# Ordering the dense phase's PSUM banks after the edge-list transposes in a two-layer GNN kernel

A Trainium2 kernel in raw Bass, reviewed for correctness before it was run.

## The reference

~~~python
import numpy as np
import jax
import jax.numpy as jnp
def _softmax(x, axis=-1):
    return jax.nn.softmax(x, axis=axis)
def _gelu(x):
    return jax.nn.gelu(x, approximate=True)
def _silu(x):
    return jax.nn.silu(x)
def _sigmoid(x):
    return jax.nn.sigmoid(x)
def _layernorm(x, axis=-1, eps=1e-05):
    m = jnp.mean(x, axis=axis, keepdims=True)
    v = jnp.var(x, axis=axis, keepdims=True)
    return (x - m) / jnp.sqrt(v + eps)
def _scatter_add(tgt, idx, src, axis=0):
    return tgt.at[idx].add(src)
def _segment_sum(src, seg, n):
    return jax.ops.segment_sum(src, seg, n)
kernel_name = 'mk_gnn_preln_d2_gnn_r8_03b80a'
def setup_inputs(seed: int=0):
    np.random.seed(seed)
    _w = jnp.asarray
    def _rec_inputs():
        import jax
        import jax.numpy as jnp
        _gk = jax.random.key(seed)
        x = -0.0003713 + 1 * jax.random.normal(jax.random.fold_in(_gk, 1), (6250, 256), jnp.float32)
        src = jax.random.randint(jax.random.fold_in(_gk, 2), (200000,), 0, 6250, jnp.int32)
        dst = jnp.minimum((6250 * jax.random.uniform(jax.random.fold_in(_gk, 3), (200000,)) ** 2.0).astype(jnp.int32), 49999)
        _o = jnp.argsort(dst, stable=True)
        src = src[_o]
        dst = dst[_o]
        edge_attr_16 = 0.000196303 + 1.00016 * jax.random.normal(jax.random.fold_in(_gk, 11), (200000, 16), jnp.float32)
        edge_type_8 = jax.random.randint(jax.random.fold_in(_gk, 13), (200000,), 0, 8, jnp.int32)
        return (x, src, dst, edge_attr_16, edge_type_8)
    x, src, dst, edge_attr_16, edge_type_8 = _rec_inputs()
    def _L0_gnn_setup():
        import jax, jax.numpy as jnp
        import numpy as np
        N_NODES = 6250
        key = jax.random.key(seed)
        ks = jax.random.split(key, 6)
        d_in, d_out = (256, 256)
        n_edges = 200000
        x = jax.random.normal(ks[0], (N_NODES, d_in), dtype=jnp.float32)
        edge_index = jax.random.randint(ks[1], (2, n_edges), 0, N_NODES, dtype=jnp.int64)
        edge_attr = jax.random.normal(ks[2], (n_edges, 16), dtype=jnp.float32)
        W1 = jax.random.normal(ks[3], (d_in, d_out), dtype=jnp.float32) * (1.0 / np.sqrt(d_in))
        b1 = jnp.zeros((d_out,), dtype=jnp.float32)
        W2 = jax.random.normal(ks[4], (d_out, d_out), dtype=jnp.float32) * (1.0 / np.sqrt(d_out))
        b2 = jnp.zeros((d_out,), dtype=jnp.float32)
        eps = jnp.zeros((1,), dtype=jnp.float32)
        return {'x': x, 'edge_index': edge_index, 'edge_attr': edge_attr, 'W1': W1, 'b1': b1, 'W2': W2, 'b2': b2, 'eps': eps}
    _L0_gnn_all = _L0_gnn_setup()
    _L0_gnn_in = {k: v for k, v in _L0_gnn_all.items() if k in ('W1', 'b1', 'W2', 'b2', 'eps')}
    del _L0_gnn_all
    def _L1_gnn_setup():
        import jax, jax.numpy as jnp
        import numpy as np
        N_NODES = 6250
        N_EDGES = 100000
        IN_FEAT = 256
        OUT_FEAT = 256
        NUM_RELS = 8
        ALPHA = 0.5
        key = jax.random.key(seed)
        k1, k2, k3, k4, k5, k6 = jax.random.split(key, 6)
        x = jax.random.normal(k1, (N_NODES, IN_FEAT), dtype=jnp.float32)
        edge_index = jax.random.randint(k2, (2, N_EDGES), 0, N_NODES, dtype=jnp.int64)
        edge_type = jax.random.randint(k3, (N_EDGES,), 0, NUM_RELS, dtype=jnp.int64)
        gain = float(np.sqrt(2.0))
        lim_w = gain * float(np.sqrt(6.0 / (IN_FEAT + OUT_FEAT)))
        weight = jax.random.uniform(k4, (NUM_RELS, IN_FEAT, OUT_FEAT), dtype=jnp.float32, minval=-lim_w, maxval=lim_w)
        loop_weight = jax.random.uniform(k5, (IN_FEAT, OUT_FEAT), dtype=jnp.float32, minval=-lim_w, maxval=lim_w)
        h_bias = jnp.zeros((OUT_FEAT,), dtype=jnp.float32)
        return {'edge_index': edge_index, 'x': x, 'edge_type': edge_type, 'weight': weight, 'h_bias': h_bias, 'loop_weight': loop_weight}
    _L1_gnn_all = _L1_gnn_setup()
    _L1_gnn_in = {k: v for k, v in _L1_gnn_all.items() if k in ('weight', 'h_bias', 'loop_weight')}
    del _L1_gnn_all
    return {'x': x, 'src': src, 'dst': dst, 'edge_attr_16': edge_attr_16, 'edge_type_8': edge_type_8, 'L0_gnn_W1': _L0_gnn_in['W1'], 'L0_gnn_b1': _L0_gnn_in['b1'], 'L0_gnn_W2': _L0_gnn_in['W2'], 'L0_gnn_b2': _L0_gnn_in['b2'], 'L0_gnn_eps': _L0_gnn_in['eps'], 'L1_gnn_weight': _L1_gnn_in['weight'], 'L1_gnn_h_bias': _L1_gnn_in['h_bias'], 'L1_gnn_loop_weight': _L1_gnn_in['loop_weight']}
def reference(x, src, dst, edge_attr_16, edge_type_8, L0_gnn_W1, L0_gnn_b1, L0_gnn_W2, L0_gnn_b2, L0_gnn_eps, L1_gnn_weight, L1_gnn_h_bias, L1_gnn_loop_weight):
    import jax
    import jax.numpy as jnp
    def _L0_gnn_ref(x, edge_index, edge_attr, W1, b1, W2, b2, eps):
        import jax, jax.numpy as jnp
        import numpy as np
        N_NODES = 6250
        src, dst = (edge_index[0], edge_index[1])
        agg = jax.ops.segment_sum(x[src], dst, num_segments=N_NODES)
        h = (1.0 + eps[0]) * x + agg
        h = jax.nn.relu(h @ W1 + b1)
        out = h @ W2 + b2
        return out
    def _L1_gnn_ref(edge_index, x, edge_type, weight, h_bias, loop_weight):
        import jax, jax.numpy as jnp
        import numpy as np
        N_NODES = 6250
        N_EDGES = 100000
        IN_FEAT = 256
        OUT_FEAT = 256
        NUM_RELS = 8
        ALPHA = 0.5
        num_nodes = x.shape[0]
        src, dst = (edge_index[0], edge_index[1])
        hx = jnp.einsum('ni,rio->rno', x, weight)
        msg = hx[edge_type, src]
        agg = jax.ops.segment_sum(msg, dst, num_segments=num_nodes)
        node_repr = agg * jnp.asarray(ALPHA, x.dtype) ** 0.5
        node_repr = node_repr + h_bias
        loop_message = x @ loop_weight
        node_repr = node_repr + loop_message * jnp.asarray(1.0 - ALPHA, x.dtype) ** 0.5
        return node_repr
    edge_index = jnp.stack([src, dst])
    h = jnp.maximum(_layernorm(x, axis=-1), 0.0)
    x = x + _L0_gnn_ref(h, edge_index, edge_attr_16, L0_gnn_W1, L0_gnn_b1, L0_gnn_W2, L0_gnn_b2, L0_gnn_eps)
    h = jnp.maximum(_layernorm(x, axis=-1), 0.0)
    x = x + _L1_gnn_ref(edge_index, h, edge_type_8, L1_gnn_weight, L1_gnn_h_bias, L1_gnn_loop_weight)
    return x
_drawn_inputs = setup_inputs
def setup_inputs(seed=0):
    import zlib
    import numpy as np
    out = dict(_drawn_inputs(seed))
    spreads = {'L0_gnn_b1': (0.0, 0.8), 'L0_gnn_b2': (0.0, 0.753), 'L1_gnn_h_bias': (0.0, 0.8)}
    factors = {}
    for name, (base, spread) in spreads.items():
        noise = np.random.default_rng([zlib.crc32(name.encode()), seed]).standard_normal(out[name].shape)
        drawn = base * np.exp(spread * noise) if base else spread * noise
        out[name] = jnp.asarray(drawn.astype(out[name].dtype))
    for name, factor in factors.items():
        out[name] = (out[name] * factor).astype(out[name].dtype)
    return out
~~~

## The kernel before

This version failed with a data race:

~~~text
PsumBankConflict: PSUM bank conflict (core 0): PE WRITE(psum) and the earlier Activation READ(psum) both use PSUM bank 4, partitions 0-31, and nothing orders them: the earlier instruction is Activation instruction #84 and engine PE is only synchronized with Activation instructions through #83. Two engines may not access one 2048-byte PSUM bank within the same 32-partition quadrant at the same time, reads included and whether or not their bytes overlap (here partitions 0-127 on Activation and 0-127 on PE): the bank is one single-ported RAM per partition and the hardware does not arbitrate. On trn2 the NEFF runs to completion and NRT reports TRAINIUM_NC_ERROR_TYPE_PSUM_COLLISION (NRT_EXEC_COMPLETED_WITH_ERR, code 1004), a colliding read can return corrupted data and a colliding Activation or DVE write is mostly dropped; measured for every pairing of a PE write, an Activation read or write and a DVE read or write in one block, clean across quadrants and across banks. Order the two with a semaphore wait, or put them on different banks. (neuron-cc's scheduler fences such pairs, in a pass concourse does not run; Tile serializes the accesses to each PSUM bank.)
Prior Instruction I-714 : ACT TensorCopy wait:S[s_listT]>=9 out=[dt.int32@idx_all_set+1568:[[3136, 128], [1, 4], [8, 98]]] in=[dt.float32@psum_set+2048:[[4096, 128], [1, 392]]]  update:S[s_listC]++1
[cut]
~~~

~~~python
import concourse.bass as bass
from concourse import mybir
from contextlib import ExitStack
F32 = mybir.dt.float32
I32 = mybir.dt.int32
ALU = mybir.AluOpType
ACT = mybir.ActivationFunctionType
AX = mybir.AxisListType
def later(n, least):
    return not isinstance(n, int) or n >= least
def gnn_program(nc, x, src, dst, edge_type, W1, b1, W2, b2, eps, Wrel, rel_bias, Wloop, out):
    N, D = x.shape
    E, = src.shape
    R = Wrel.shape[0]
    P = 128
    C = D // P
    KT = 8
    GE = KT * P
    NG = -(-E // GE)
    TAIL = E - (NG - 1) * GE
    TAIL_P = TAIL // KT
    NB = 2
    GB = NG // NB
    SLOTS = 4
    ROUNDS = NG // SLOTS
    W = P
    NT = -(-N // P)
    LAST = (NT - 1) * P
    LEFT = N - LAST
    SPLIT = LEFT // 16 * 16
    EARLY = NT - 1
    ACC = N + W
    ST = 4
    SETS = (NT - 1) // ST
    XS = 4
    TURNS = SETS // XS
    FREE_BANKS = 2
    NCONST = 8
    PLAN = 6
    MSG_BANK = (5, 6, 7, 5)
    PAD_P = (GB - 1) // 32 * 32
    NOWHERE = 1 << 14
    HALF = 0.5 ** 0.5
    LN_EPS = 1e-5
    NCH = R * D // 512
    RC = 512 // D
    assert NG == NB * GB and NG == SLOTS * ROUNDS and TAIL % KT == 0 and (NT - 1) % (XS * ST) == 0
    assert NOWHERE > N + W and NCH == 4 and C == 2
    h0_rows = nc.dram_tensor("h0_rows", (N, D), F32, kind="Internal").ap()
    msg_rows = nc.dram_tensor("msg_rows", (NT * P, R * D), F32, kind="Internal").ap()
    msg_table = msg_rows.rearrange("n (r d) -> (n r) d", r=R)
    rest_rows = nc.dram_tensor("rest_rows", (NT * P, D), F32, kind="Internal").ap()
    with ExitStack() as ctx:
        def sb(name, shape, dt=F32):
            return ctx.enter_context(nc.sbuf_tensor(name, shape, dt))
        def sem(name):
            return ctx.enter_context(nc.semaphore(name))
        sums = sb("sums", [P, C, ACC])
        rows = sb("rows", [P, SLOTS, KT, D])
        onehot = sb("onehot", [P, 2, KT, W])
        idx_all = sb("idx_all", [P, 2, NG, KT], I32)
        idx = sb("idx", [P, SLOTS, KT], I32)
        ready = sb("ready", [1, NG])
        ready_i = sb("ready_i", [1, NG], I32)
        done_f = sb("done_f", [1, NG + 1])
        tile_i = sb("tile_i", [1, NG + 1], I32)
        turn_i = sb("turn_i", [1, NG], I32)
        ones = sb("ones", [1, NG])
        steps_back = sb("steps_back", [P, NG])
        zeros = sb("zeros", [P, C, P])
        dst_all = sb("dst_all", [P, NG, KT])
        local = sb("local", [P, NG + 1, KT])
        base_f = sb("base_f", [P, NG])
        base_i = sb("base_i", [P, NG], I32)
        check = sb("check", [P, 4])
        in_windows = sb("in_windows", [P, 1], I32)
        iota_i = sb("iota_i", [P, W], I32)
        iota_w = sb("iota_w", [P, W])
        window = sb("window", [P, W])
        part_i = sb("part_i", [P, 1], I32)
        part_f = sb("part_f", [P, 1])
        ident = sb("ident", [P, P])
        first = sb("first", [P, P])
        w1 = sb("w1", [P, C, D])
        w2 = sb("w2", [P, C, D])
        wrel = sb("wrel", [P, C, R, D])
        wloop = sb("wloop", [P, C, D])
        b1_c = sb("b1_c", [P, C])
        b2_r = sb("b2_r", [P, D])
        bias_r = sb("bias_r", [P, D])
        eps1 = sb("eps1", [P, 1])
        lneps = sb("lneps", [P, 1])
        xin = sb("xin", [P, XS, ST, D])
        h_out = sb("h_out", [P, 2, ST, D])
        stats = sb("stats", [P, 2, ST, 6])
        meanvar = sb("meanvar", [P, 2, ST, 2])
        std = sb("std", [P, 2, ST])
        rstd = sb("rstd", [P, 2, ST])
        shift = sb("shift", [P, 2, ST])
        hidden = sb("hidden", [P, C, P])
        x1 = sb("x1", [P, D])
        h1t = sb("h1t", [P, C, P])
        msg = sb("msg", [P, R * D])
        turned = sb("turned", [P, C, P])
        x_in = sb("x_in", [P, D])
        x_b2 = sb("x_b2", [P, D])
        x1_bias = sb("x1_bias", [P, D])
        rest = sb("rest", [P, D])
        h1 = sb("h1", [P, D])
        out_sb = sb("out_sb", [P, D])
        room = [wrel[:, 0], wrel[:, 1], msg[:].rearrange("p (r d) -> p r d", r=R),
                onehot[:].rearrange("p q k w -> p (q k w)").rearrange("p (r d) -> p r d", r=R)]
        def as_blocks(ap):
            return ap[0:GB].rearrange("p r d -> p (r d)").rearrange("p (b e) -> p b e", b=NB)
        raws = src_raw, type_raw, dst_raw = [as_blocks(room[n].bitcast(I32)) for n in range(3)]
        src_f, src_scaled, to_msg_f, dst_f = (as_blocks(room[n]) for n in (3, 0, 1, 2))
        psum = ctx.enter_context(nc.psum_tensor("psum", [P, 8, 512], F32))
        bank = [psum[:, n] for n in range(8)]
        s_pad = sem("s_pad")
        s_lists = sem("s_lists")
        s_float = sem("s_float")
        s_const = sem("s_const")
        s_iota = sem("s_iota")
        s_ident = sem("s_ident")
        s_weights = sem("s_weights")
        s_eps_in = sem("s_eps_in")
        s_eps = sem("s_eps")
        s_listT = sem("s_listT")
        s_listC = sem("s_listC")
        s_base = sem("s_base")
        s_base_c = sem("s_base_c")
        s_local = sem("s_local")
        s_viol = sem("s_viol")
        s_max = sem("s_max")
        s_maxT = sem("s_maxT")
        s_flag = sem("s_flag")
        s_xin = [sem(f"s_xin{n}") for n in range(XS)]
        s_stats = sem("s_stats")
        s_mv = sem("s_mv")
        s_std = sem("s_std")
        s_rstd = sem("s_rstd")
        s_shift = sem("s_shift")
        s_h0 = sem("s_h0")
        s_h0t = sem("s_h0t")
        s_self = [sem(f"s_self{n}") for n in range(C)]
        s_h0st = [sem(f"s_h0st{n}") for n in range(2)]
        s_free = [sem(f"s_free{n}") for n in range(SLOTS)]
        s_idx = [sem(f"s_idx{n}") for n in range(SLOTS)]
        s_rows = [sem(f"s_rows{n}") for n in range(SLOTS)]
        s_onehot = sem("s_onehot")
        s_group = sem("s_group")
        s_added = sem("s_added")
        s_window = sem("s_window")
        s_sums = sem("s_sums")
        s_plan = sem("s_plan")
        s_x = sem("s_x")
        s_y1 = sem("s_y1")
        s_hid = sem("s_hid")
        s_zero = sem("s_zero")
        s_y2 = sem("s_y2")
        s_xb = sem("s_xb")
        s_x1 = sem("s_x1")
        s_x1b = sem("s_x1b")
        s_stats3 = sem("s_stats3")
        s_mv3 = sem("s_mv3")
        s_std3 = sem("s_std3")
        s_rstd3 = sem("s_rstd3")
        s_shift3 = sem("s_shift3")
        s_h1 = sem("s_h1")
        s_h1tp = sem("s_h1tp")
        s_h1t = sem("s_h1t")
        s_msg = [sem(f"s_msg{n}") for n in range(NCH)]
        s_msgc = [sem(f"s_msgc{n}") for n in range(NCH)]
        s_loop = sem("s_loop")
        s_rest = sem("s_rest")
        s_msgst = sem("s_msgst")
        s_restst = sem("s_restst")
        s_rin = sem("s_rin")
        s_fin = sem("s_fin")
        s_fint = sem("s_fint")
        s_out = sem("s_out")
        s_outst = sem("s_outst")
        s_pass = {e: sem(f"s_pass_{e}") for e in ("pool", "act", "dve")}
        set_rows = "(t p) d -> p t d"
        block = ctx.enter_context(nc.Block())
        def set_of(rows_ap, n):
            return rows_ap[bass.ds(n * ST * P, ST * P), :].rearrange(set_rows, p=P)
        @block.sync
        def _(sp):
            for n in range(XS):
                sp.dma_start(xin[:, n], set_of(x, n)).then_inc(s_xin[n], 16)
            sp.dma_start(eps1[:], eps.partition_broadcast(P)).then_inc(s_eps_in, 16)
            sp.wait_ge(s_pad, 1)
            for raw, flat in zip(raws, (src, edge_type, dst)):
                g = 0
                for b, m in ((0, GB), (1, GB - 2), (1, 1)):
                    p0 = g - GB * b
                    sp.dma_start(raw[p0:p0 + m, b, :],
                                 flat[g * GE:(g + m) * GE].rearrange("(g e) -> g e", e=GE)).then_inc(s_lists, 16)
                    g += m
                sp.dma_start(raw[GB - 1:GB, 1, 0:TAIL],
                             flat[(NG - 1) * GE:E].rearrange("(g e) -> g e", g=1)).then_inc(s_lists, 16)
            def h0_set(n, s):
                sp.wait_ge(s_h0, n + 1)
                if isinstance(n, int) and n == SETS:
                    for a, z in ((0, SPLIT), (SPLIT, LEFT)):
                        sp.dma_start(h0_rows[LAST + a:LAST + z, :], h_out[a:z, s % 2, 0]).then_inc(s_h0st[s % 2], 16)
                else:
                    sp.dma_start(set_of(h0_rows, n), h_out[:, s % 2]).then_inc(s_h0st[s % 2], 16)
            with sp.Fori(0, TURNS - 1) as i:
                for s in range(XS):
                    h0_set(XS * i + s, s)
                    sp.dma_start(xin[:, s], set_of(x, XS * i + s + XS)).then_inc(s_xin[s], 16)
            h0_set(SETS - XS, 0)
            sp.dma_start(xin[0:LEFT, 0, 0], x[LAST:N, :]).then_inc(s_xin[0], 16)
            for s in range(1, XS + 1):
                h0_set(SETS - XS + s, s)
            def feed(layer):
                with sp.Fori(0, ROUNDS) as i:
                    for b in range(SLOTS):
                        sp.wait_ge(s_free[b], i + (layer * ROUNDS + 1))
                        sp.dma_start(idx[:, b], idx_all[:, layer, bass.ds(SLOTS * i + b, 1), :].rearrange(
                            "p g k -> p (g k)")).then_inc(s_idx[b], 16)
            sp.wait_ge(s_listC, 4)
            feed(0)
            sp.wait_ge(s_listC, 12)
            feed(1)
        @block.gpsimd
        def _(pool):
            nc.gpsimd.iota(iota_i[:], pattern=[[1, W]], base=0, channel_multiplier=0)
            nc.gpsimd.iota(part_i[:], pattern=[[0, 1]], base=0, channel_multiplier=1).then_inc(s_const, 1)
            pool.wait_ge(s_lists, 16 * 12)
            nc.gpsimd.tensor_copy(src_f, src_raw).then_inc(s_float, 1)
            nc.gpsimd.tensor_copy(dst_f, dst_raw).then_inc(s_float, 1)
            pool.wait_ge(s_float, 1)
            nc.gpsimd.tensor_scalar(src_scaled, src_f, float(R), None, ALU.mult).then_inc(s_float, 1)
            nc.gpsimd.tensor_copy(to_msg_f, type_raw).then_inc(s_float, 1)
            pool.wait_ge(s_float, 4)
            nc.gpsimd.tensor_tensor(to_msg_f, to_msg_f, src_scaled, ALU.add).then_inc(s_float, 1)
            def gather(layer, table):
                with pool.Fori(0, ROUNDS) as i:
                    for b in range(SLOTS):
                        pool.wait_ge(s_idx[b], 16 * i + 16 * (layer * ROUNDS + 1))
                        pool.sem_inc(s_pass["pool"], 1)
                        for k in range(KT):
                            pool.indirect_dma_start(
                                out=rows[:, b, k], out_offset=None, in_=table,
                                in_offset=bass.IndirectOffsetOnAxis(ap=idx[:, b, k:k + 1], axis=0),
                            ).then_inc(s_rows[b], 16)
            pool.wait_ge(s_h0st[0], 16 * (SETS // 2 + 2))
            pool.wait_ge(s_h0st[1], 16 * (SETS // 2))
            gather(0, h0_rows)
            pool.wait_ge(s_msgst, 16 * NT)
            gather(1, msg_table)
        @block.scalar
        def _(act):
            def std_set(n, s, tiles):
                act.wait_ge(s_mv, n + 1)
                nc.scalar.activation(std[:, s % 2, 0:tiles], meanvar[:, s % 2, 0:tiles, 1], ACT.Sqrt,
                                     bias=lneps[:]).then_inc(s_std, 1)
            def self_set(n, s, tiles):
                act.wait_ge(s_h0t, n + 1)
                act.sem_inc(s_pass["act"], 1)
                nc.scalar.activation(sums[:, 1, bass.ds(n * (ST * P), tiles * P)],
                                     bank[2 * (s % 2) + 1][:, 0:tiles * P], ACT.Copy, scale=eps1[:]
                                     ).then_inc(s_self[1], 1)
            def h0_set(n, s, stores, tiles):
                act.wait_ge(s_shift, n + 1)
                if later(n, 2):
                    act.wait_ge(s_h0t, n - 1)
                    act.wait_ge(s_h0st[s % 2], 16 * stores)
                for t in range(tiles):
                    last = nc.scalar.activation(h_out[:, s % 2, t], xin[:, s, t], ACT.Relu,
                                                bias=shift[:, s % 2, t:t + 1], scale=rstd[:, s % 2, t:t + 1])
                last.then_inc(s_h0, 1)
            def set_step(n, s, stores, tiles):
                std_set(n, s, tiles)
                if later(n, 1):
                    self_set(n - 1, s - 1, ST)
                h0_set(n, s, stores, tiles)
            act.wait_ge(s_eps, 1)
            for s in range(XS):
                set_step(s, s, s // 2, ST)
            with act.Fori(1, TURNS) as i:
                for s in range(XS):
                    set_step(XS * i + s, s, XS // 2 * i + s // 2, ST)
            set_step(SETS, 0, SETS // 2, 1)
            self_set(SETS, 0, 1)
            for n in range(3 * NB * 2):
                a, b, h = n // (NB * 2), n // 2 % NB, n % 2
                act.wait_ge(s_listT, n + 1)
                to = (idx_all[:, 0], dst_all[:], idx_all[:, 1])[a]
                nc.scalar.copy(to[:, b * GB:(b + 1) * GB, 4 * h:4 * h + 4].rearrange("p g k -> p k g"),
                               bank[4 + n % 4][:, 0:4 * GB].rearrange("p (k g) -> p k g", k=4)
                               ).then_inc(s_listC, 1)
            for to, of in ((b2_r[:], b2.partition_broadcast(P)),
                           (bias_r[:], rel_bias.partition_broadcast(P)),
                           (w1[:], W1.rearrange("(k p) d -> p k d", p=P)),
                           (w2[:], W2.rearrange("(k p) d -> p k d", p=P)),
                           (wloop[:], Wloop.rearrange("(k p) d -> p k d", p=P)),
                           (wrel[:, 0], Wrel[:, 0:P].rearrange("r p d -> p r d")),
                           (wrel[:, 1], Wrel[:, P:D].rearrange("r p d -> p r d"))):
                act.dma_start(to, of).then_inc(s_weights, 16)
            act.dma_start(b1_c[:], b1.rearrange("(o p) -> p o", p=P), allow_slow_non_contiguous=True
                          ).then_inc(s_weights, 16)
            act.wait_ge(s_weights, 16 * NCONST)
            act.wait_ge(s_plan, PLAN)
            early = act.value_load(tile_i[0:1, NG:NG + 1], min_val=0, max_val=EARLY)
            act.dma_start(x_in[:], x[0:P, :]).then_inc(s_x, 16)
            def tile_of(rows_ap, j):
                return rows_ap[bass.ds(j * P, P), :]
            def messages(j, n):
                act.wait_ge(s_msg[n], j + 1)
                nc.scalar.copy(msg[:, 512 * n:512 * (n + 1)], bank[MSG_BANK[n]]).then_inc(s_msgc[n], 1)
            def dense(j, g, done):
                act.wait_ge(s_y1, j + 1)
                for o in range(C):
                    last = nc.scalar.activation(hidden[:, o], bank[4][:, o * P:(o + 1) * P], ACT.Relu,
                                                bias=b1_c[:, o:o + 1])
                last.then_inc(s_hid, 1)
                nc.scalar.copy(sums[:, :, bass.ds(j * P, P)], zeros[:]).then_inc(s_zero, 1)
                act.wait_ge(s_mv3, j + 1)
                nc.scalar.activation(std[:, 0, 0:1], meanvar[:, 0, 0, 1:2], ACT.Sqrt,
                                     bias=lneps[:]).then_inc(s_std3, 1)
                act.wait_ge(s_xb, j + 1)
                act.sem_inc(s_pass["act"], 1)
                with act.If(j < NT - 2):
                    act.dma_start(x_in[:], tile_of(x, nc.s_assert_within(
                        j + 1, 1, NT - 2))).then_inc(s_x, 16)
                with act.Else():
                    act.dma_start(x_in[0:LEFT], x[LAST:N, :]).then_inc(s_x, 16)
                act.wait_ge(s_shift3, j + 1)
                nc.scalar.activation(h1[:], x1[:], ACT.Relu, bias=shift[:, 0, 0:1], scale=rstd[:, 0, 0:1]
                                     ).then_inc(s_h1, 1)
                act.wait_ge(s_h1tp, j + 1)
                nc.scalar.copy(h1t[:], bank[4][:, 0:C * P].rearrange("p (c n) -> p c n", c=C)
                               ).then_inc(s_h1t, 1)
                act.wait_ge(s_msgst, 16 * j)
                messages(j, 0)
                messages(j, 2)
                for n in range(NCH):
                    act.wait_ge(s_msgc[n], j + 1)
                act.dma_start(tile_of(msg_rows, j), msg[:]).then_inc(s_msgst, 16)
                act.wait_ge(s_rest, j + 1)
                act.dma_start(tile_of(rest_rows, j), rest[:]).then_inc(s_restst, 16)
            def finish(j, g, done):
                if g is not None:
                    act.wait_ge(s_added, g + (done + FREE_BANKS))
                act.sem_inc(s_pass["act"], 1)
                nc.scalar.copy(turned[:], sums[:, :, bass.ds(j * P, P)]).then_inc(s_fin, 1)
                act.wait_ge(s_out, j + 1)
                act.sem_inc(s_pass["act"], 1)
                with act.If(j < NT - 1):
                    whole = nc.s_assert_within(j, 0, NT - 2)
                    act.dma_start(tile_of(out, whole), out_sb[:]).then_inc(s_outst, 16)
                    act.dma_start(rest[:], tile_of(rest_rows, whole + 1)).then_inc(s_rin, 16)
                with act.Else():
                    for a, z in ((0, SPLIT), (SPLIT, LEFT)):
                        act.dma_start(out[LAST + a:LAST + z, :], out_sb[a:z]).then_inc(s_outst, 16)
            def tiles(layer, work):
                with act.Fori(0, ROUNDS) as i:
                    for b in range(SLOTS):
                        g = SLOTS * i + b
                        turn = act.value_load(turn_i[0:1, bass.ds(g, 1)], min_val=0, max_val=1)
                        with act.If(turn == 1):
                            j = act.value_load(tile_i[0:1, bass.ds(g, 1)], min_val=0, max_val=EARLY)
                            work(j, g, layer * NG)
                act.wait_ge(s_sums, layer + 1)
                with act.Fori(early, NT) as j:
                    work(j, None, 0)
            tiles(0, dense)
            act.wait_ge(s_restst, 16 * NT)
            act.dma_start(rest[:], rest_rows[0:P, :]).then_inc(s_rin, 16)
            tiles(1, finish)
            act.wait_ge(s_outst, 16 * (NT + 1))
        @block.vector
        def _(dve):
            def stage_in(i, n, s, tiles):
                dve.wait_ge(s_xin[s], 16 * (i + 1))
                for t in range(tiles):
                    last = nc.vector.bn_stats(stats[:, s % 2, t], xin[:, s, t])
                last.then_inc(s_stats, 1)
                dve.wait_ge(s_stats, n + 1)
                dve.sem_inc(s_pass["dve"], 1)
                for t in range(tiles):
                    last = nc.vector.bn_aggr(meanvar[:, s % 2, t], stats[:, s % 2, t])
                last.then_inc(s_mv, 1)
            def stage_norm(n, s, tiles):
                s %= 2
                dve.wait_ge(s_std, n + 1)
                nc.vector.reciprocal(rstd[:, s, 0:tiles], std[:, s, 0:tiles]).then_inc(s_rstd, 1)
                dve.wait_ge(s_rstd, n + 1)
                nc.vector.scalar_tensor_tensor(out=shift[:, s, 0:tiles], in0=meanvar[:, s, 0:tiles, 0],
                                               scalar=-1.0, in1=rstd[:, s, 0:tiles],
                                               op0=ALU.mult, op1=ALU.mult).then_inc(s_shift, 1)
            def stage_self(n, s, tiles):
                dve.wait_ge(s_h0t, n + 1)
                nc.vector.tensor_scalar(sums[:, 0, bass.ds(n * (ST * P), tiles * P)],
                                        bank[2 * (s % 2)][:, 0:tiles * P], eps1[:], None, ALU.mult
                                        ).then_inc(s_self[0], 1)
            for raw, pad in zip(raws, (0, 0, NOWHERE)):
                last = nc.vector.memset(raw[PAD_P:GB, 1, TAIL:GE], pad)
            last.then_inc(s_pad, 1)
            nc.vector.memset(lneps[:], LN_EPS)
            nc.vector.memset(first[:], 0.0)
            nc.vector.memset(zeros[:], 0.0)
            nc.vector.memset(ones[:], 1.0)
            nc.vector.memset(done_f[:], 0.0)
            nc.vector.memset(local[:, NG], -1.0)
            nc.vector.memset(sums[:, :, N:ACC], 0.0).then_inc(s_iota, 1)
            dve.wait_ge(s_const, 1)
            nc.vector.tensor_copy(iota_w[:], iota_i[:])
            nc.vector.tensor_copy(part_f[:], part_i[:]).then_inc(s_iota, 1)
            dve.wait_ge(s_iota, 2)
            nc.vector.memset(first[0:1, :], 1.0)
            nc.vector.tensor_scalar(ident[:], iota_w[:], part_f[:], None, ALU.is_equal).then_inc(s_ident, 1)
            dve.wait_ge(s_eps_in, 16)
            nc.vector.tensor_scalar_add(eps1[:], eps1[:], 1.0).then_inc(s_eps, 1)
            dve.wait_ge(s_eps, 1)
            stage_in(0, 0, 0, ST)
            stage_norm(0, 0, ST)
            for s in range(1, XS):
                stage_in(0, s, s, ST)
                stage_self(s - 1, s - 1, ST)
                stage_norm(s, s, ST)
            with dve.Fori(1, TURNS) as i:
                for s in range(XS):
                    stage_in(i, XS * i + s, s, ST)
                    stage_self(XS * i + s - 1, s - 1, ST)
                    stage_norm(XS * i + s, s, ST)
            stage_in(TURNS, SETS, 0, 1)
            stage_self(SETS - 1, XS - 1, ST)
            stage_norm(SETS, 0, 1)
            stage_self(SETS, 0, 1)
            dve.wait_ge(s_base, 1)
            nc.vector.tensor_copy(base_f[:], bank[0][:, 0:NG])
            nc.vector.tensor_copy(base_i[:], bank[0][:, 0:NG]).then_inc(s_base_c, 1)
            dve.wait_ge(s_base_c, 1)
            nc.vector.tensor_tensor(local[:, 0:NG], dst_all[:], base_f[:].unsqueeze(2).broadcast_to([P, NG, KT]),
                                    ALU.subtract).then_inc(s_local, 1)
            dve.wait_ge(s_local, 1)
            mid = onehot[:].rearrange("p q k w -> p (q k w)")[:, 0:NG * KT].rearrange("p (g k) -> p g k", k=KT)
            nc.vector.tensor_scalar(mid, local[:, 0:NG], -(W - 1) / 2, None, ALU.add).then_inc(s_viol, 1)
            dve.wait_ge(s_viol, 1)
            nc.vector.tensor_reduce(check[:, 0:1], mid[:, 0:NG - 1], axis=AX.XY, op=ALU.max,
                                    apply_absolute_value=True)
            nc.vector.tensor_reduce(check[0:TAIL_P, 2:3], mid[0:TAIL_P, NG - 1], axis=AX.X, op=ALU.max,
                                    apply_absolute_value=True).then_inc(s_viol, 1)
            dve.wait_ge(s_viol, 2)
            nc.vector.tensor_tensor(check[0:TAIL_P, 0:1], check[0:TAIL_P, 0:1], check[0:TAIL_P, 2:3],
                                    ALU.max).then_inc(s_viol, 1)
            nc.vector.tensor_tensor(steps_back[:, 0:NG - 1], base_f[:, 0:NG - 1], base_f[:, 1:NG],
                                    ALU.subtract).then_inc(s_viol, 1)
            dve.wait_ge(s_viol, 4)
            nc.vector.tensor_reduce(check[:, 3:4], steps_back[:, 0:NG - 1], axis=AX.X, op=ALU.max
                                    ).then_inc(s_viol, 1)
            dve.wait_ge(s_viol, 5)
            nc.vector.scalar_tensor_tensor(out=check[:, 0:1], in0=check[:, 3:4], scalar=float(W),
                                           in1=check[:, 0:1], op0=ALU.mult, op1=ALU.max).then_inc(s_max, 1)
            dve.wait_ge(s_maxT, 1)
            nc.vector.tensor_reduce(check[0:1, 1:2], bank[1][0:1, 0:P], axis=AX.X, op=ALU.max).then_inc(s_max, 1)
            dve.wait_ge(s_max, 2)
            nc.vector.tensor_scalar(in_windows[0:1, :], check[0:1, 1:2], W / 2, None, ALU.is_lt).then_inc(s_flag, 1)
            nc.vector.tensor_scalar(ready_i[:], base_i[0:1, :], W.bit_length() - 1, None, ALU.arith_shift_right
                                    ).then_inc(s_plan, 1)
            dve.wait_ge(s_plan, 1)
            nc.vector.tensor_scalar(ready[:], ready_i[:], float(EARLY), None, ALU.min).then_inc(s_plan, 1)
            dve.wait_ge(s_plan, 2)
            dve.wait_ge(s_flag, 1)
            nc.vector.tensor_copy(check[0:1, 2:3], in_windows[0:1, :]).then_inc(s_plan, 1)
            dve.wait_ge(s_plan, 3)
            nc.vector.tensor_scalar(ready[:], ready[:], check[0:1, 2:3], None, ALU.mult).then_inc(s_plan, 1)
            dve.wait_ge(s_plan, 4)
            nc.vector.tensor_tensor_scan(out=done_f[:, 1:NG + 1], data0=ones[:], data1=ready[:], initial=0.0,
                                         op0=ALU.add, op1=ALU.min).then_inc(s_plan, 1)
            dve.wait_ge(s_plan, 5)
            nc.vector.tensor_copy(tile_i[:], done_f[:])
            nc.vector.tensor_tensor(turn_i[:], done_f[:, 1:NG + 1], done_f[:, 0:NG], ALU.subtract
                                    ).then_inc(s_plan, 1)
            dve.wait_ge(s_plan, PLAN)
            windowed = dve.value_load(in_windows[0:1, 0:1], min_val=0, max_val=1)
            def one_hots(q, nodes, dests):
                return nc.vector.tensor_tensor(
                    onehot[:, q], nodes.unsqueeze(1).broadcast_to([P, KT, W]),
                    dests.rearrange("p g k -> p (g k)").unsqueeze(2).broadcast_to([P, KT, W]), ALU.is_equal)
            def add(q, at):
                cols = sums[:, :, bass.ds(at, W)]
                return nc.vector.tensor_tensor(cols, cols, psum[:, 2 * q:2 * q + C, 0:W], ALU.add)
            early = dve.value_load(tile_i[0:1, NG:NG + 1], min_val=0, max_val=EARLY)
            def accumulate(layer, before, after):
                with dve.If(windowed == 1):
                    done = layer * NG
                    one_hots(0, iota_w[:], local[:, 0:1, :]).then_inc(s_onehot, 1)
                    with dve.Fori(0, ROUNDS) as i:
                        for b in range(SLOTS):
                            g, q = SLOTS * i + b, b % 2
                            at = dve.value_load(base_i[0:1, bass.ds(g, 1)], min_val=0, max_val=N - 1)
                            turn = dve.value_load(turn_i[0:1, bass.ds(g, 1)], min_val=0, max_val=1)
                            j = dve.value_load(tile_i[0:1, bass.ds(g, 1)], min_val=0, max_val=EARLY)
                            one_hots(1 - q, iota_w[:], local[:, bass.ds(g + 1, 1), :]).then_inc(s_onehot, 1)
                            with dve.If(turn == 1):
                                before(j)
                            dve.wait_ge(s_group, g + (done + 1))
                            dve.sem_inc(s_free[b], 1)
                            dve.wait_ge(s_added, g + (done + FREE_BANKS))
                            add(q, at).then_inc(s_added, 1)
                            with dve.If(turn == 1):
                                after(j)
                    dve.wait_ge(s_added, done + NG + FREE_BANKS)
                with dve.Else():
                    done = layer * NG * NT
                    with dve.Fori(0, ROUNDS) as i:
                        for b in range(SLOTS):
                            g = SLOTS * i + b
                            nc.vector.tensor_scalar(window[:], iota_w[:], -float(W), None, ALU.add
                                                    ).then_inc(s_window, 1)
                            with dve.Fori(0, NT) as w:
                                n = g * NT + w
                                dve.wait_ge(s_window, n + g + (layer * NG * (NT + 1) + 1))
                                nc.vector.tensor_scalar(window[:], window[:], float(W), None, ALU.add
                                                        ).then_inc(s_window, 1)
                                dve.wait_ge(s_window, n + g + (layer * NG * (NT + 1) + 2))
                                one_hots(0, window[:], dst_all[:, bass.ds(g, 1), :]).then_inc(s_onehot, 1)
                                dve.wait_ge(s_group, n + (done + 1))
                                dve.wait_ge(s_added, n + (done + FREE_BANKS))
                                add(0, w * W).then_inc(s_added, 1)
                            dve.sem_inc(s_free[b], 1)
                    dve.wait_ge(s_added, done + NG * NT + FREE_BANKS)
                dve.sem_inc(s_sums, 1)
                with dve.Fori(early, NT) as j:
                    before(j)
                    after(j)
            for c in range(C):
                dve.wait_ge(s_self[c], SETS + 1)
            dve.sem_inc(s_added, FREE_BANKS)
            dve.wait_ge(s_weights, 16 * NCONST)
            def dense_before(j):
                dve.wait_ge(s_x, 16 * j + 16)
                nc.vector.tensor_tensor(x_b2[:], x_in[:], b2_r[:], ALU.add).then_inc(s_xb, 1)
                dve.wait_ge(s_xb, j + 1)
                dve.wait_ge(s_y2, j + 1)
                nc.vector.tensor_tensor(x1[:], x_b2[:], bank[4][:, C * P:C * P + D], ALU.add).then_inc(s_x1, 1)
                dve.wait_ge(s_x1, j + 1)
                nc.vector.bn_stats(stats[:, 0, 0], x1[:]).then_inc(s_stats3, 1)
                dve.wait_ge(s_stats3, j + 1)
                dve.sem_inc(s_pass["dve"], 1)
                nc.vector.bn_aggr(meanvar[:, 0, 0], stats[:, 0, 0]).then_inc(s_mv3, 1)
                dve.wait_ge(s_std3, j + 1)
                nc.vector.reciprocal(rstd[:, 0, 0:1], std[:, 0, 0:1]).then_inc(s_rstd3, 1)
                dve.wait_ge(s_rstd3, j + 1)
                nc.vector.scalar_tensor_tensor(out=shift[:, 0, 0:1], in0=meanvar[:, 0, 0, 0:1], scalar=-1.0,
                                               in1=rstd[:, 0, 0:1], op0=ALU.mult, op1=ALU.mult
                                               ).then_inc(s_shift3, 1)
                nc.vector.tensor_tensor(x1_bias[:], x1[:], bias_r[:], ALU.add).then_inc(s_x1b, 1)
            def messages(j, n):
                dve.wait_ge(s_msg[n], j + 1)
                nc.vector.tensor_copy(msg[:, 512 * n:512 * (n + 1)], bank[MSG_BANK[n]]).then_inc(s_msgc[n], 1)
            def dense_after(j):
                dve.wait_ge(s_msgst, 16 * j)
                messages(j, 1)
                dve.wait_ge(s_x1b, j + 1)
                dve.wait_ge(s_restst, 16 * j)
                dve.wait_ge(s_loop, j + 1)
                nc.vector.scalar_tensor_tensor(out=rest[:], in0=bank[4][:, C * P:C * P + D], scalar=HALF,
                                               in1=x1_bias[:], op0=ALU.mult, op1=ALU.add).then_inc(s_rest, 1)
                messages(j, 3)
            accumulate(0, dense_before, dense_after)
            def finish(j):
                dve.wait_ge(s_rin, 16 * j + 16)
                dve.wait_ge(s_outst, 16 * j)
                dve.wait_ge(s_fint, j + 1)
                nc.vector.scalar_tensor_tensor(out=out_sb[:], in0=bank[5][:, 0:D], scalar=HALF,
                                               in1=rest[:], op0=ALU.mult, op1=ALU.add).then_inc(s_out, 1)
            dve.wait_ge(s_zero, NT)
            accumulate(1, lambda j: None, finish)
        @block.tensor
        def _(pe):
            for b in range(SLOTS):
                pe.sem_inc(s_free[b], 1)
            pe.wait_ge(s_ident, 1)
            def turn_h0(n, s, tiles):
                s %= 2
                pe.wait_ge(s_h0, n + 1)
                if later(n, 2):
                    for c in range(C):
                        pe.wait_ge(s_self[c], n - 1)
                for t in range(tiles):
                    for c in range(C):
                        last = nc.tensor.transpose(bank[2 * s + c][:, t * P:(t + 1) * P],
                                                   h_out[:, s, t, c * P:(c + 1) * P], ident[:])
                last.then_inc(s_h0t, 1)
            for s in range(XS):
                turn_h0(s, s, ST)
            with pe.Fori(1, TURNS) as i:
                for s in range(XS):
                    turn_h0(XS * i + s, s, ST)
            turn_h0(SETS, 0, 1)
            n = 0
            for flat, ready in ((src_f, 1), (dst_f, 2), (to_msg_f, 5)):
                pe.wait_ge(s_float, ready)
                for b in range(NB):
                    for h in range(2):
                        if n >= 4:
                            pe.wait_ge(s_listC, n - 3)
                        for k in range(4):
                            last = nc.tensor.transpose(bank[4 + n % 4][:, k * GB:(k + 1) * GB],
                                                       flat[0:GB, b, 4 * h + k:GE:KT], ident[0:GB, 0:GB])
                        last.then_inc(s_listT, 1)
                        n += 1
            pe.wait_ge(s_listC, 8)
            for c in range(C):
                pe.wait_ge(s_self[c], SETS + 1)
            nc.tensor.matmul(bank[0][:, 0:NG], first[:], dst_all[:, :, 0], start=True, stop=True
                             ).then_inc(s_base, 1)
            pe.wait_ge(s_max, 1)
            nc.tensor.matmul(bank[1][0:1, 0:P], check[:, 0:1], ident[:], start=True, stop=True
                             ).then_inc(s_maxT, 1)
            pe.wait_ge(s_plan, PLAN)
            windowed = pe.value_load(in_windows[0:1, 0:1], min_val=0, max_val=1)
            def window_sums(b, q):
                for k in range(KT):
                    for c in range(C):
                        last = nc.tensor.matmul(bank[2 * q + c][:, 0:W], rows[:, b, k, c * P:(c + 1) * P],
                                                onehot[:, q, k], start=k == 0, stop=k == KT - 1)
                return last
            early = pe.value_load(tile_i[0:1, NG:NG + 1], min_val=0, max_val=EARLY)
            def accumulate(layer, before, after):
                with pe.If(windowed == 1):
                    done = layer * NG
                    with pe.Fori(0, ROUNDS) as i:
                        for b in range(SLOTS):
                            g = SLOTS * i + b
                            turn = pe.value_load(turn_i[0:1, bass.ds(g, 1)], min_val=0, max_val=1)
                            j = pe.value_load(tile_i[0:1, bass.ds(g, 1)], min_val=0, max_val=EARLY)
                            with pe.If(turn == 1):
                                pe.wait_ge(s_added, g + (done + FREE_BANKS))
                                before(j)
                            pe.wait_ge(s_rows[b], 16 * KT * i + 16 * KT * (layer * ROUNDS + 1))
                            pe.wait_ge(s_onehot, g + (layer * (NG + 1) + 1))
                            pe.wait_ge(s_added, g + (done + 1))
                            window_sums(b, b % 2).then_inc(s_group, 1)
                            with pe.If(turn == 1):
                                after(j)
                with pe.Else():
                    done = layer * NG * NT
                    with pe.Fori(0, ROUNDS) as i:
                        for b in range(SLOTS):
                            g = SLOTS * i + b
                            with pe.Fori(0, NT) as w:
                                pe.wait_ge(s_rows[b], 16 * KT * i + 16 * KT * (layer * ROUNDS + 1))
                                pe.wait_ge(s_onehot, g * NT + w + (done + 1))
                                pe.wait_ge(s_added, g * NT + w + (done + FREE_BANKS))
                                window_sums(b, 0).then_inc(s_group, 1)
                pe.wait_ge(s_sums, layer + 1)
                with pe.Fori(early, NT) as j:
                    before(j)
                    after(j)
            pe.wait_ge(s_weights, 16 * NCONST)
            def dense_before(j):
                pe.wait_ge(s_rest, j)
                for o in range(C):
                    for k in range(C):
                        last = nc.tensor.matmul(bank[4][:, o * P:(o + 1) * P], w1[:, k, o * P:(o + 1) * P],
                                                sums[:, k, bass.ds(j * P, P)], start=k == 0, stop=k == C - 1)
                last.then_inc(s_y1, 1)
                pe.wait_ge(s_hid, j + 1)
                for k in range(C):
                    last = nc.tensor.matmul(bank[4][:, C * P:C * P + D], hidden[:, k], w2[:, k],
                                            start=k == 0, stop=k == C - 1)
                last.then_inc(s_y2, 1)
            def messages(j, n):
                for k in range(C):
                    last = nc.tensor.matmul(bank[MSG_BANK[n]], h1t[:, k],
                                            wrel[:, k, RC * n:RC * (n + 1)].rearrange("p r d -> p (r d)"),
                                            start=k == 0, stop=k == C - 1)
                last.then_inc(s_msg[n], 1)
            def dense_after(j):
                pe.wait_ge(s_h1, j + 1)
                for c in range(C):
                    last = nc.tensor.transpose(bank[4][:, c * P:(c + 1) * P], h1[:, c * P:(c + 1) * P], ident[:])
                last.then_inc(s_h1tp, 1)
                pe.wait_ge(s_h1t, j + 1)
                for n, before in ((0, 3), (1, 1), (2, 2)):
                    pe.wait_ge(s_msgc[before], j)
                    messages(j, n)
                for k in range(C):
                    last = nc.tensor.matmul(bank[4][:, C * P:C * P + D], h1t[:, k], wloop[:, k],
                                            start=k == 0, stop=k == C - 1)
                last.then_inc(s_loop, 1)
                pe.wait_ge(s_msgc[0], j + 1)
                messages(j, 3)
            accumulate(0, dense_before, dense_after)
            def finish(j):
                pe.wait_ge(s_fin, j + 1)
                pe.wait_ge(s_out, j)
                for c in range(C):
                    last = nc.tensor.transpose(bank[5][:, c * P:(c + 1) * P], turned[:, c], ident[:])
                last.then_inc(s_fint, 1)
            pe.wait_ge(s_msgc[3], NT)
            accumulate(1, lambda j: None, finish)
_INS = ['x', 'src', 'dst', 'edge_type_8', 'L0_gnn_W1', 'L0_gnn_b1', 'L0_gnn_W2', 'L0_gnn_b2', 'L0_gnn_eps',
        'L1_gnn_weight', 'L1_gnn_h_bias', 'L1_gnn_loop_weight']
def kernel(**inputs):
    import numpy as _np
    import concourse.bacc as _bacc
    from concourse import mybir as _mybir
    from concourse.bass_utils import run_bass_kernel_spmd as _run
    nc = _bacc.Bacc("TRN2", target_bir_lowering=False, num_devices=1)
    arrays, args = {}, []
    for name in _INS:
        a = _np.ascontiguousarray(inputs[name])
        arrays[f"in_{name}_dram"] = a
        args.append(nc.dram_tensor(f"in_{name}_dram", a.shape, _mybir.dt.from_np(a.dtype), kind="ExternalInput").ap())
    out = nc.dram_tensor("out_dram", inputs['x'].shape, _mybir.dt.float32, kind="ExternalOutput").ap()
    gnn_program(nc, *args, out)
    r = _run(nc, [arrays], core_ids=[0])
    return r.results[0]["out_dram"]
~~~

## The change

The kernel runs two pre-norm graph layers. Sorted edges are gathered in groups of 1024, summed into 128-node windows by one-hot matmuls, and each node tile's dense work starts once its sums are complete. Banks 4 to 7 first carry the transposes that lay out the edge lists and later serve the dense matmuls. The change makes the tensor engine wait for all of the scalar engine's list copies before it enters the dense phase, so that those banks are handed over in order.

~~~diff
--- before.py
+++ after.py
@@ -655,8 +655,9 @@
                 with pe.Fori(early, NT) as j:
                     before(j)
                     after(j)
             pe.wait_ge(s_weights, 16 * NCONST)
+            pe.wait_ge(s_listC, n)
             def dense_before(j):
                 pe.wait_ge(s_rest, j)
                 for o in range(C):
                     for k in range(C):
~~~

## The check

The check is the build for the chip, then a run in the instruction-level simulator with its race detector on. The run must end, and the outputs must be finite and agree with the reference within bounds. The ways it can end:

A. it passes
B. a data race: two accesses to the same memory (SBUF, PSUM or DRAM) that nothing orders, a PSUM bank conflict among them
C. a semaphore race: a wait that different increments can meet, or an increment or clear that is not ordered with a wait and can change what the wait sees
D. deadlock or hang: instructions wait on each other for ever, whether the build finds the cycle, the simulator stops, or the run times out
E. NaN or inf turns up in an output or on the way
F. wrong values: finite, but they differ from the reference by more than the check allows
G. a read of memory that was never written or still holds another tile's data, or an access out of bounds
H. the build refuses the kernel: no space, an operand or instruction that the hardware rules do not allow, or a check of the builder such as low-precision accumulation
I. the chip stops the program with an error

## The review, before the run

Sizes: NG=196, ROUNDS=49, NT=49, EARLY=48, LEFT=106, FREE_BANKS=2.

**The added wait.** In the tensor block `n` starts at 0 and is incremented 3·2·2 times, so `pe.wait_ge(s_listC, n)` waits for 12. The `n` in `turn_h0`, `messages` and `dense_after` is local to each. Only ACT's 12 list copies increment `s_listC`, and SP already waits for 12. ACT needs only `s_listT`, whose 12 increments PE has issued by then, so there is no cycle. Before, PE knew of 8 copies. Copies 8 to 11 read banks 4, 5, 6 and 7, and all four are now covered before the first dense write.

**Bank 4, per tile.**
- y1 follows `pe.wait_ge(s_rest, j)`, which covers DVE's loop read of the previous tile. The previous h1t read is covered by `s_h1t`.
- y2 follows `s_hid`, so ACT has finished reading.
- The h1 transposes follow `s_h1`. That goes back through `s_shift3` and `s_x1` to DVE's y2 read.
- The loop matmul follows `s_h1t`.

ACT and DVE never read the bank together.

**Banks 5 to 7.** Chunk 0 waits on `s_msgc[3]` ≥ j, and chunk 3 on `s_msgc[0]` ≥ j+1. Chunks 1 and 2 wait on their own counters. Layer 1 reuses bank 5 after `pe.wait_ge(s_msgc[3], NT)`, then after `s_out`.

**Banks 0 to 3.** `s_added` starts at 2. PE's wait for g+done+1 means the add of g−2 is finished, so its bank pair is free. Earlier readers are closed by `s_self` ≥ 13 and `s_plan` ≥ 6.

**sums.** A turn at g requires base[g] ≥ 128(j+1) and s_added ≥ g+done+2, so tile j is complete. ACT zeroes it after `s_y1`. DVE's add of group g touches only columns from 128(j+1) on, so the bytes are disjoint. Layer 1 adds wait for `s_zero` ≥ NT. The largest window ends at 6249+128=6377, within ACC=6378.

**One-hots, idx, rows.** A one-hot buffer is rewritten only after the `s_group` wait for its last reader. The layer offset NG+1 matches one initial build plus 196. `s_free` gets 1 from PE and then 49 from DVE, each DVE increment causally later, so layer 1's first wait for 50 is exact. `s_rows` is waited at the full 128 per slot and round.

**Small buffers.**
- x_in is reloaded after `s_xb`, and the extra load at j=48 has no reader.
- DVE's next shift, rstd and x1 writes follow ACT's h1 read through PE's `s_msg[1]`.
- msg waits for `s_msgst` on both writers and for all four `s_msgc` before its store.
- rest and out_sb follow `s_restst`, `s_rin` and `s_outst`. The final count is 48+2=50, matching `16 * (NT + 1)`.

**Progress.** DVE's `before(j)` needs nothing from the current group's matmul. PE's `after(j)` follows that matmul, and DVE's `after(j)` follows its add. ACT's chunks 0 and 2, PE's chunk 3 and DVE's chunks 1 and 3 form no cycle. Layer 1's `s_fin`, `s_fint`, `s_out` chain is linear.

**Values.** `src*8+type` matches the `(n r) d` table view. Padded edges gather row 0 and their one-hot is zero, because NOWHERE lies outside every window. Late groups hold about 16 edges per node, so they span about 64 nodes and the windowed path runs. About one tile completes per several groups, and early is 48. The HALF scale appears once on the loop term and once on the aggregate. Rows 106 to 127 of the last tile are stale but finite, and are never gathered or stored to out.

**Build.** The change adds one static wait before a branch. Other waits already stand there.

**Least trusted place.** The previous run stopped at the first dense matmul, so the dense tiles and layer 1 have no simulator evidence. Within them, ACT's zeroing of `sums` beside unordered DVE adds relies on the detector comparing exact bytes. Those accesses are strided over the C dimension.

Chances: A 82%, B 8%, C 2%, D 3%, E 1%, F 2%, G 1%, H 1%, I 0%.

Forecast: A

## The result

The version failed with a semaphore race.

~~~text
SemaphoreRace: The program ends on core 0 but no engine of the core is ordered after these semaphore increments. Wait for each on core 0 before the program ends (a plain Pool drain also waits for Pool's own DMAs):
  semaphore $151 s_x: Activation (I-1131) (incremented it to 800)
~~~

## The repair

A later version passed the same check. Against the failing version:

~~~diff
--- before.py
+++ after.py
@@ -369,6 +369,7 @@
                 with act.Fori(early, NT) as j:
                     work(j, None, 0)
             tiles(0, dense)
+            act.wait_ge(s_x, 16 * (NT + 1))
             act.wait_ge(s_restst, 16 * NT)
             act.dma_start(rest[:], rest_rows[0:P, :]).then_inc(s_rin, 16)
             tiles(1, finish)
~~~

## Why

**Where the fault is.** The fault lies in the `x_in` prefetch on the scalar engine, in lines the change did not touch. `s_x` counts the completions of those loads, 16 each.

**Increments.** N = 6250 gives NT = 49.

- One load is issued before the tiles: `act.dma_start(x_in[:], x[0:P, :]).then_inc(s_x, 16)`.
- `dense` then issues one more for every tile. Under `with act.If(j < NT - 2):` that is j = 0 to 46, 47 loads, which fetch tiles 1 to 47.
- `act.dma_start(x_in[0:LEFT], x[LAST:N, :]).then_inc(s_x, 16)` stands in the `Else`. It runs for j = 47 and again for j = 48.
- The load at j = 47 is the one tile 48 needs. The load at j = 48 fetches the same rows again for a tile that does not exist.

The total is 1 + 47 + 2 = 50 loads, so `s_x` ends at 800.

**Waits.** The only wait on `s_x` is DVE's `dve.wait_ge(s_x, 16 * j + 16)`. At j = 48 it asks for 16·48 + 16 = 784. Nothing waits for 800, so no engine is ordered after the fiftieth completion.

That is the tool's message: "no engine of the core is ordered after these semaphore increments", with `s_x` "incremented it to 800". By the count above, that completion belongs to the load issued at j = 48.

**Why it showed only now.** The same loads and the same wait are in the earlier version, which stopped on the bank 4 conflict. With `pe.wait_ge(s_listC, n)` (n = 12) the run gets past that conflict and reaches the end of the program, where this check reports. The added wait takes no part in this fault.

**The repair.** One line was added after `tiles(0, dense)`: `act.wait_ge(s_x, 16 * (NT + 1))`. Its value is 16·50 = 800, exactly the final count. ACT issued all 50 loads before it reaches the wait, and a load once issued depends on no later instruction of ACT, so the wait cannot block for ever. From there ACT, and hence the end of the program, is ordered after the last load.

This is a real ordering and does not merely silence the check. It leaves the useless transfer in place. Issuing no load at j = 48 would remove the cause and leave `s_x` ending at 784, which DVE already waits for; that form is not run.

The neighbouring `act.wait_ge(s_restst, 16 * NT)` was there before and guards another semaphore.

**What the runs settle.** The repaired version differs from the failing one by this one line and passes the same check. The dense tiles, layer 1 and the numbers therefore needed no other change to pass this check.

**What they do not settle.** Some increments made by the engines themselves also go past every wait on their semaphore. In the windowed path `s_onehot` ends at 394 while PE waits for at most 393, and the `s_pass` semaphores are never waited on. The message lists only a DMA completion. The exact rule by which the check passes over the others is not shown.

## On a chip

Harm to the output is unlikely. By the code, the extra load is issued after DVE's last read of `x_in` (`act.wait_ge(s_xb, j + 1)`), nobody reads the buffer again, and the whole of layer 1 still runs after its issue. The Trainium skill's DMA page says that only the full semaphore count shows that a transfer has landed and that a DMA's semaphore must be 0 at its first use, so an increment arriving after the program's end could in principle disturb later use of that semaphore; nothing shown says this would happen here.

## The review in hindsight

The review had the faulty transfer in hand: "x_in is reloaded after `s_xb`, and the extra load at j=48 has no reader." It took a load without a reader to be harmless: its line speaks only of the buffer `x_in`. It does not say who waits for that load's semaphore.

A load that nobody reads is the very one whose completion nobody has cause to wait for. The count would have shown it: 50 loads make 800, and `dve.wait_ge(s_x, 16 * j + 16)` reaches 784 at j = 48.

The review made just this comparison for `s_outst`, "The final count is 48+2=50, matching `16 * (NT + 1)`", but not for `s_x`, and gave C 2%.

Its account of the added wait was right: the run got past the bank conflict. The place it trusted least, the zeroing of `sums`, needed no change in the passing version.

## What to carry to other kernels

For every semaphore that a DMA increments, compare its final total with the largest value any engine waits for. A prefetch loop that issues one load more than it consumes can leave the last completion unordered at the end of the program unless some wait covers the full total (a plain Pool drain also waits for Pool's own DMAs). Finding that a transfer has no reader is the moment to look for its wait: either do not issue it or wait for it. When a fix lets a run get further, count the ends of all semaphores again, because faults in untouched lines may first show then.
